# A change to a kernel

A Trainium2 kernel in raw Bass. Each change is traced through the code before it is run; then its result is given, and at the end why.

## The inputs

From the reference program:

~~~python
kernel_name = 'mk_adaln_d1_jaxref_r8_2d99ca'
_drawn_inputs = setup_inputs
def setup_inputs(seed: int=0):
    np.random.seed(seed)
    _w = jnp.asarray
    def _L0_attn_setup():
        import jax, jax.numpy as jnp
        import numpy as np
        B, S, D = (2, 256, 128)
        H = 16
        DK = 128
        DV = 128
        EPS = 1e-05
        key = jax.random.key(seed)
        k1, k2, k3, k4 = jax.random.split(key, 4)
        x = jax.random.normal(k1, (B, S, D), dtype=jnp.float32)
        Wq = jax.random.normal(k2, (DK, D), dtype=jnp.float32) * 0.02
        Wk = jax.random.normal(k3, (DK, D), dtype=jnp.float32) * 0.02
        Wv = jax.random.normal(k4, (DV, D), dtype=jnp.float32) * 0.02
        return {'x': x, 'Wq': Wq, 'Wk': Wk, 'Wv': Wv}
    _L0_attn_in = _L0_attn_setup()
    def _L0_ffn_setup():
        import jax, jax.numpy as jnp
        import numpy as np
        B, S, D, H, E, K = (2, 256, 128, 256, 8, 2)
        key = jax.random.key(seed)
        ks = jax.random.split(key, 8)
        s_in = 1.0 / np.sqrt(D)
        s_hid = 1.0 / np.sqrt(H)
        return {'x': jax.random.normal(ks[0], (B, S, D), dtype=jnp.float32), 'w1': jax.random.normal(ks[1], (E, D, H), dtype=jnp.float32) * s_in, 'b1': jax.random.normal(ks[2], (E, H), dtype=jnp.float32) * 0.01, 'w2': jax.random.normal(ks[3], (E, D, H), dtype=jnp.float32) * s_in, 'b2': jax.random.normal(ks[4], (E, H), dtype=jnp.float32) * 0.01, 'w3': jax.random.normal(ks[5], (E, H, D), dtype=jnp.float32) * s_hid, 'b3': jax.random.normal(ks[6], (E, D), dtype=jnp.float32) * 0.01, 'gate_w': jax.random.normal(ks[7], (D, E), dtype=jnp.float32) * s_in}
    _L0_ffn_in = _L0_ffn_setup()
    _L0_c = _w((lambda *s: np.random.randn(*s).astype(np.float32) * 0.05)(16, 128))
    _L0_wmod = _w((lambda *s: np.random.randn(*s).astype(np.float32) * 0.05)(128, 6 * 128) * 128 ** (-0.5))
    _d = {'L0_attn_x': _L0_attn_in['x'], 'L0_attn_Wq': _L0_attn_in['Wq'], 'L0_attn_Wk': _L0_attn_in['Wk'], 'L0_attn_Wv': _L0_attn_in['Wv'], 'L0_ffn_w1': _L0_ffn_in['w1'], 'L0_ffn_b1': _L0_ffn_in['b1'], 'L0_ffn_w2': _L0_ffn_in['w2'], 'L0_ffn_b2': _L0_ffn_in['b2'], 'L0_ffn_w3': _L0_ffn_in['w3'], 'L0_ffn_b3': _L0_ffn_in['b3'], 'L0_ffn_gate_w': _L0_ffn_in['gate_w'], 'L0_c': _L0_c, 'L0_wmod': _L0_wmod}
    _x0 = _d['L0_attn_x']
    _d['L0_attn_x'] = jax.random.normal(jax.random.fold_in(jax.random.key(seed), 1), (16, 512, 128), dtype=_x0.dtype)
    del _x0
    return _d
def setup_inputs(seed=0):
    import zlib
    import numpy as np
    out = dict(_drawn_inputs(seed))
    spreads = {}
    factors = {'L0_attn_Wq': 8.0,
     'L0_attn_Wk': 8.0,
     'L0_attn_Wv': 8.0,
     'L0_ffn_b1': 50.381,
     'L0_ffn_b2': 53.035,
     'L0_ffn_b3': 30.673}
    for name, (base, spread) in spreads.items():
        noise = np.random.default_rng([zlib.crc32(name.encode()), seed]).standard_normal(out[name].shape)
        drawn = base * np.exp(spread * noise) if base else spread * noise
        out[name] = jnp.asarray(drawn.astype(out[name].dtype))
    for name, factor in factors.items():
        out[name] = (out[name] * factor).astype(out[name].dtype)
    return out
~~~

## The kernel

This version passes the check below. Parts that the changes do not touch are left out, as marked.

~~~python
from contextlib import ExitStack
import numpy as np
import concourse.bass as bass
from concourse import mybir
F32 = mybir.dt.float32
BF16 = mybir.dt.bfloat16
F32R = mybir.dt.float32r
U32 = mybir.dt.uint32
I32 = mybir.dt.int32
ALU = mybir.AluOpType
ACT = mybir.ActivationFunctionType
AX_X = mybir.AxisListType.X
P = 128
NB, S, D = 16, 512, 128
HEADS, DK = 16, 8
G = D // DK
TOK = S // HEADS
PARTS = 3
Q_SLOTS = ((0, 3, 0), (3, 2, 1), (5, 1, 2))
K_SLOTS = (0, 3), (3, 2), (5, 1)
ROWS = 6 * DK
HALF = 64
N8 = HEADS // 2
QUADS = 16
STEPS = 4 * QUADS
LAG = 13
LOADS = 2 * len(Q_SLOTS)
MOVES = 2
PAIR = 2 * TOK
MCOLS = 32
BUFS = 3
TT = S // P
E, HID = 8, 256
HC = HID // P
EPS = 1e-5
GROUPS = ((0, 12), (12, 16))
BLK = 512
BT = BLK // P
BLOCKS = [((last - first) * S * 2 + E * (BLK - 1)) // BLK for first, last in GROUPS]
CAPS = [(last - first) * S + BLK for first, last in GROUPS]
BASES = [sum(E * cap for cap in CAPS[:g]) for g in range(len(GROUPS))]
SPARE = sum(E * cap for cap in CAPS)
WIDE = D + 2
AT_W, AT_TOKEN = D, D + 1
IDLE_TOKEN = 2 * NB * S
IDLE = 16
IDLE_STEP = 2 * 2 * TT
RING = 7
Y_RING = 4
W3B = HC * D + 2 * HC
TWO_ONES = 0x3F803F80
DMA = 16
def misc_uses(b):
    uses = [
        (0, "x_turn", b + 1, 0), (1, "max_rows", b - 1, 1), (2, "q", b + 1, 0), (3, "k", b + 1, 0),
        (4, "v", b + 1, 0), (5, "h_turn", b - 3, 0), (7, "logits", b - 3, 0), (8, "mean", b - 2, 0),
        (9, "max_rows", b, 0), (10, "var", b - 2, 0), (12, "pos", b - 3, 0), (15, "z_turn", b - 2, 0),
    ]
    if b == NB:
        uses = sorted(uses + [(3, "count", 0, 0)])
    return [u for u in uses if 0 <= u[2] < NB]
def misc_table():
    order = [("x_turn", 0, 0), ("q", 0, 0), ("k", 0, 0), ("v", 0, 0)]
    for b in range(NB + 1):
        order += [u[1:] for u in misc_uses(b)]
    order += [
        ("h_turn", 14, 0), ("logits", 14, 0), ("mean", 15, 0), ("pos", 14, 0), ("var", 15, 0), ("z_turn", 15, 0),
        ("h_turn", 15, 0), ("logits", 15, 0), ("pos", 15, 0), ("count", 1, 0),
    ]
    return {u: n for n, u in enumerate(order)}
MISC = misc_table()
def misc_index(what, b, g=0):
    return MISC[(what, b, g)]
def group_of(f):
    return 0 if f < GROUPS[0][1] else 1
def head(group, h):
    return h % 2, 2 * group + h // 2
def build(nc, x, wqT, wkT, wvT, w1, b1T, w2, b2T, w3, b3, gate_w, cT, wmod, out):
    ctx = ExitStack()
    with ctx:
        def sb(name, shape, dt=F32):
            return ctx.enter_context(nc.sbuf_tensor(name, shape, dt))
        def sem(name):
            return ctx.enter_context(nc.semaphore(name))
        def dram(name, shape, dt=F32):
            return nc.dram_tensor(name, shape, dt, kind="Internal").ap()
# ... lines 87 to 102 left out
        before = sb("before", [P, P])
# ... lines 104 to 117 left out
        mod = sb("mod", [P, 6, NB])
# ... lines 119 to 125 left out
        x_in = sb("x_in", [P, TT, D])
        x_stats = sb("x_stats", [P, TT, 6])
        x_mv = sb("x_mv", [P, TT, 2])
        x_ve = sb("x_ve", [P, TT])
        x_rstd = sb("x_rstd", [P, TT])
        x_shift = sb("x_shift", [P, TT])
        x_norm = sb("x_norm", [P, TT, D])
# ... lines 133 to 143 left out
        max_rows = sb("max_rows", [PARTS * MCOLS, P], BF16)
# ... lines 145 to 155 left out
        y_mean = sb("y_mean", [P, 1])
# ... lines 157 to 160 left out
        y_rstd = sb("y_rstd", [P, 1])
        y_scale = sb("y_scale", [P, 1])
# ... lines 163 to 175 left out
        logits = sb("logits", [P, TT, E])
# ... lines 177 to 207 left out
        with ExitStack() as attention:
            for i in range(BUFS):
                Qt.append(attention.enter_context(nc.sbuf_tensor(f"Qt{i}", [P, N8, S], BF16)))
                Kt.append(attention.enter_context(nc.sbuf_tensor(f"Kt{i}", [P, N8, S], BF16)))
# ... lines 212 to 232 left out
        bank = [ctx.enter_context(nc.psum_tensor(f"bank{i}", [P, S], F32)) for i in range(8)]
# ... lines 234 to 260 left out
        s_misc_full = sem("s_misc_full")
        s_misc_read = sem("s_misc_read")
        s_x_in = sem("s_x_in")
        s_x_stats = sem("s_x_stats")
        s_x_mv = sem("s_x_mv")
        s_x_ve = sem("s_x_ve")
        s_x_rstd = sem("s_x_rstd")
        s_x_shift = sem("s_x_shift")
        s_x_norm = sem("s_x_norm")
# ... lines 270 to 275 left out
        s_q_landed = sem("s_q_landed")
        s_k_landed = sem("s_k_landed")
        s_v_relaid = sem("s_v_relaid")
        s_v_loaded = sem("s_v_loaded")
# ... lines 280 to 300 left out
        s_y_rstd = sem("s_y_rstd")
        s_y_scale = sem("s_y_scale")
        s_y_shift = sem("s_y_shift")
        s_z = sem("s_z")
# ... lines 305 to 354 left out
        def over_stages(eng, stage):
            for b in range(NB + 1):
                stage(b, b % 2)
        def b_is(b, n):
            return isinstance(b, int) and b == n
        def has(b, first, last):
            return not isinstance(b, int) or first <= b <= last
        def later(b, n=1):
            return not isinstance(b, int) or b >= n
        N_CONST = 17
        TABLE = 15
        N_BLOCKS = sum(BLOCKS)
        def block_at_n(n):
            g = 0 if n < BLOCKS[0] else 1
            return g, n - sum(BLOCKS[:g])
        def scattered(eng, n):
            eng.wait_ge(s_y_scattered[n % Y_RING], (n // Y_RING + 1) * BT * DMA)
        def wait_apart(eng, semaphore, value):
            eng.wait_ge(semaphore, value)
        def split(eng, src, rest, parts, done, k):
            eng.tensor_copy(parts[:, 0], src).then_inc(done[0], 1)
            eng.wait_ge(done[0], k + 1)
            eng.tensor_tensor(rest, src, parts[:, 0], ALU.subtract).then_inc(done[1], 1)
            wait_apart(eng, done[1], k + 1)
            eng.tensor_copy(parts[:, 1], rest).then_inc(done[2], 1)
            eng.wait_ge(done[2], k + 1)
            eng.tensor_tensor(parts[:, 2], rest, parts[:, 1], ALU.subtract).then_inc(done[3], 1)
        def set_ones(eng, buf, done):
            for first in (32, HALF + 32):
# ... lines 384 to 386 left out
        def _(sp):
# ... lines 388 to 390 left out
            ):
                sp.dma_start(dst, src).then_inc(s_w, DMA)
            def x_load(b):
                if later(b):
                    wait_apart(sp, s_x_norm, TT * b)
                sp.dma_start(x_in[:], x[b].rearrange("(t p) c -> p t c", p=P)).then_inc(s_x_in, DMA)
            def front_store(b, what):
                if what == "x_turn":
                    wait_apart(sp, s_misc_read, misc_index("x_turn", b) + 1)
                    sp.dma_start(h_dram[b], hT[:]).then_inc(s_h_stored, DMA)
                if what == "q":
                    sp.wait_ge(s_split_q[3], b + 1)
                    for i in range(PARTS):
                        sp.dma_start(q_dram[i].rearrange("d n g s -> g d n s"),
                                     q_parts[:, i].rearrange("c (n s) -> c n s", s=TOK)).then_inc(s_q_stored, DMA)
                if what == "k":
                    sp.wait_ge(s_split_k[3], b + 1)
                    for i in range(PARTS):
                        sp.dma_start(k_dram[i].rearrange("d n g s -> g d n s"),
                                     k_parts[:, i].rearrange("c (n s) -> c n s", s=TOK)).then_inc(s_k_stored, DMA)
                if what == "v":
                    sp.wait_ge(s_misc_read, misc_index("v", b) + 1)
                    sp.dma_start(v_dram.rearrange("(t p) c -> p t c", p=P), v_f[:]).then_inc(s_v_stored, DMA)
            def q_load(b):
                buf = b % BUFS
                if b >= BUFS:
                    sp.wait_ge(s_b, (b - BUFS + 1) * STEPS)
                elif b:
                    sp.wait_ge(s_w_rest, 2)
                sp.wait_ge(s_q_stored, (b + 1) * PARTS * DMA)
                for a in range(2):
                    for slot, count, part in Q_SLOTS:
                        row = HALF * a + DK * slot
                        sp.dma_start(Qt[buf][row:row + DK * count].rearrange("r n q -> r (n q)"),
                                     q_dram[part:part + 1, :, N8 * a:N8 * a + N8]
                                     .rearrange("i d n g s -> i d (n g s)")
                                     .broadcast_to([count, DK, N8 * S])).then_inc(s_q_landed, DMA)
            def k_load(b):
                buf = b % BUFS
                if b >= BUFS:
                    sp.wait_ge(s_b, (b - BUFS + 1) * STEPS)
                elif b == 0:
                    sp.wait_ge(s_clear, 3)
                else:
                    sp.wait_ge(s_clear_odd, 2 * b)
                    sp.wait_ge(s_b3_stored, DMA)
                sp.wait_ge(s_k_stored, (b + 1) * PARTS * DMA)
                for a in range(2):
                    for slot, count in K_SLOTS:
                        row = HALF * a + DK * slot
                        sp.dma_start(Kt[buf][row:row + DK * count].rearrange("r n q -> r (n q)"),
                                     k_dram[0:count, :, N8 * a:N8 * a + N8]
                                     .rearrange("j d n g s -> (j d) (n g s)")).then_inc(s_k_landed, DMA)
            def v_load(b):
                if later(b):
                    wait_apart(sp, s_v_relaid, b)
                sp.wait_ge(s_v_stored, (b + 1) * DMA)
                for g in range(4):
                    sp.dma_start(
                        v_land[32 * g:32 * g + TOK].rearrange("p (n i) d -> p n (i d)", n=HEADS),
                        v_dram.rearrange("(n p) (g w) -> g p n w", p=TOK, g=4)[g]).then_inc(s_v_loaded, DMA)
            def back_load(b, par):
                if later(b):
                    sp.wait_ge(s_y, b)
                wait_apart(sp, s_h_stored, (b + 1) * DMA)
                sp.dma_start(h_back[:], h_dram[b]).then_inc(s_back, DMA)
                for i in range(2):
                    sp.wait_ge(s_o_stored[i], (b + 1) * 2 * DMA)
                for a in range(2):
                    for i in range(2):
                        row = 32 * (a + 2 * i)
                        sp.dma_start(den[HALF * a:HALF * a + HALF, TOK * i:TOK * i + TOK],
                                     o_dram[par, row + DK].rearrange("j (g s) -> j g s", s=TOK))\
                            .then_inc(s_den, DMA)
                for a in range(2):
                    for i in range(2):
                        row = 32 * (a + 2 * i)
                        sp.dma_start(num[:, 2 * a + i],
                                     o_dram[par, row:row + DK].rearrange("d j (g s) -> g d j s", s=TOK))\
                            .then_inc(s_back, DMA)
            def inv_store(b, par):
                sp.wait_ge(s_inv, b + 1)
                sp.dma_start(inv_dram[par].rearrange("g (k x) -> k g x", x=PAIR), inv[:]).then_inc(s_inv_stored, DMA)
            def inv_load(b, par):
                sp.wait_ge(s_inv_stored, (b + 1) * DMA)
                sp.dma_start(den_inv[:], inv_dram[par].rearrange("(g o) s -> g o s", o=1).broadcast_to([G, DK, S]))\
                   .then_inc(s_back, DMA)
            def x_back_load(b):
                if later(b):
                    wait_apart(sp, s_misc_read, misc_index("z_turn", b - 1) + 1)
                sp.dma_start(x_back[:], x[b].rearrange("(t p) c -> p t c", p=P)).then_inc(s_x_back, DMA)
            def x2_store(b):
                wait_apart(sp, s_misc_read, misc_index("z_turn", b) + 1)
                sp.dma_start(x2_dram[b].rearrange("(t p) c -> p t c", p=P), x2_out[:]).then_inc(s_x2_stored, DMA)
            def mod_load(f):
                if f >= 2:
                    sp.wait_ge(s_h_row, 2 * (f - 1))
                elif f == 0:
                    sp.wait_ge(s_mod_stored, DMA)
                sp.dma_start(mod_all[:, f % 2].rearrange("p j c -> p (j c)"), mod_dram[f:f + 1]
                             .broadcast_to([P, 3 * D])).then_inc(s_mod_all[f % 2], DMA)
            def idle_fill(k):
                sp.wait_ge(s_idle_row, k + 2)
                first = SPARE + IDLE_STEP * P * k
                sp.dma_start(rows_dram[first:first + IDLE_STEP * P].rearrange("(p j) c -> p (j c)", p=P),
                             rows[:].rearrange("p f k t c -> p (f k t c)")).then_inc(s_idle_filled, DMA)
            def idle_store(g):
                sp.wait_ge(s_table, TABLE * (g + 1))
                for e in range(E):
                    at = sp.value_load(idle_at[g][0:1, e:e + 1], min_val=0, max_val=SPARE)
                    idle = SPARE + e * BLK
                    sp.dma_start(rows_dram[bass.ds(at, BLK)], rows_dram[idle:idle + BLK]).then_inc(s_idle, DMA)
            def group_ready(g):
                for par in range(2):
                    count = sum(1 for f in range(GROUPS[g][1]) if f % 2 == par)
                    sp.wait_ge(s_scattered[par], 2 * TT * count * DMA)
                sp.wait_ge(s_idle, E * (g + 1) * DMA)
            def row_load(n):
# ... lines 509 to 531 left out
                sp.dma_start(y2_in[:, b % 2].rearrange("p t k c -> p t (k c)"),
                             y2_dram[2 * S * b:2 * S * (b + 1)].rearrange("(t p k) c -> p t (k c)", p=P, k=2))\
                    .then_inc(s_y2_in[b % 2], DMA)
            def f_store(b):
                sp.wait_ge(s_fin, b + 1)
                sp.dma_start(out[b].rearrange("(t p) c -> p t c", p=P), y_out[:, b % 2]).then_inc(s_out[b % 2], DMA)
            def stage(b, par):
                if has(b, 0, NB - 3):
                    x_load(b + 2)
                if has(b, 2, NB + 1):
                    x_back_load(b - 2)
                if has(b, 3, NB + 2):
                    x2_store(b - 3)
                    mod_load(b - 3)
                if has(b, 0, NB - 2):
                    front_store(b + 1, "x_turn")
                if b in (1, 2):
                    idle_fill(2 * b - 2)
                if has(b, 2, NB + 1):
                    inv_store(b - 2, par)
                    inv_load(b - 2, par)
                if b == NB:
                    idle_store(0)
                if has(b, 0, NB - 2):
                    front_store(b + 1, "q")
                    front_store(b + 1, "v")
                    q_load(b + 1)
                    front_store(b + 1, "k")
                    v_load(b + 1)
                    k_load(b + 1)
                if has(b, 1, NB):
                    back_load(b - 1, 1 - par)
                if b in (1, 2):
                    idle_fill(2 * b - 1)
            x_load(0)
            for dst, src in ((w_raw[0], w1), (w_raw[1], w2)):
                sp.dma_start(dst, src.rearrange("e i h -> i e h")).then_inc(s_expert_w, DMA)
            for c in range(HC):
                sp.dma_start(w3b_all[:, :, c * D:(c + 1) * D], w3[:, c * P:(c + 1) * P].rearrange("e p d -> p e d"))\
                    .then_inc(s_expert_w, DMA)
# ... lines 572 to 614 left out
        def _(pool):
# ... lines 616 to 644 left out
            pool.affine_select(out=first_e[:], in_=first_e[:], compare_op=ALU.is_ge, fill=0.0, base=0,
                               pattern=[[1, E], [-1, E]], channel_multiplier=0).then_inc(s_first_e, 1)
            def split_q(b):
                wait_apart(pool, s_misc_read, misc_index("q", b) + 1)
                if later(b):
                    wait_apart(pool, s_q_stored, b * PARTS * DMA)
                split(pool, q_f[:], q_rest[:], q_parts, s_split_q, b)
            def split_k(b):
                wait_apart(pool, s_misc_read, misc_index("k", b) + 1)
                if later(b):
                    wait_apart(pool, s_k_stored, b * PARTS * DMA)
                split(pool, k_f[:], k_rest[:], k_parts, s_split_k, b)
            def split_max(b, side):
                n = 2 * b + side
                pool.wait_ge(s_max, (n + 1) * STEPS // 2)
                if n:
                    pool.wait_ge(s_misc_full, misc_index("max_rows", (n - 1) // 2, (n - 1) % 2) + 1)
                split(pool, neg_max[:, side], max_rest[:], max_parts[:].rearrange("p a i n -> p i a n"), s_split_max, n)
            def relay_v(b, par):
                wait_apart(pool, s_v_loaded, (b + 1) * 4 * DMA)
                if later(b, 2):
                    wait_apart(pool, s_pv, (b - 1) * QUADS)
                pool.tensor_copy(Vt[:, par, :, 0:DK], v_land[:]).then_inc(s_v_relaid, 1)
            def x_power(b):
                pool.wait_ge(s_x_ve, b + 1)
                pool.tensor_tensor(x_rstd[:], x_ve[:], neg_half[:], ALU.pow).then_inc(s_x_rstd, 1)
            def y_power(b):
                pool.wait_ge(s_misc_read, misc_index("var", b) + 1)
                pool.tensor_tensor(y_rstd[:], y_ve[:], neg_half[:, 0:1], ALU.pow).then_inc(s_y_rstd, 1)
            def add_h(b):
                pool.wait_ge(s_back, (b + 1) * 6 * DMA)
                for a in range(2):
                    half = slice(S // 2 * a, S // 2 * (a + 1))
                    pool.tensor_tensor(attn[:, half].rearrange("p (j i s) -> p j i s", j=4, i=2),
                                       num[:, 2 * a:2 * a + 2].rearrange("p i (j s) -> p j i s", s=TOK),
                                       den_inv[:, half].rearrange("p (j i s) -> p j i s", j=4, i=2), ALU.mult)\
                        .then_inc(s_attn, 1)
                pool.wait_ge(s_attn, 2 * (b + 1))
                if later(b):
                    pool.wait_ge(s_z, b)
                pool.tensor_tensor(y[:], attn[:], h_back[:], ALU.add).then_inc(s_y, 1)
            def front_power(f):
                pool.wait_ge(s_f_ve, f + 1)
                pool.tensor_tensor(f_rstd[:], f_ve[:], neg_half[:], ALU.pow).then_inc(s_f_rstd, 1)
            def front_rows(f):
                par = f % 2
                front_power(f)
                pool.wait_ge(s_f_rstd, f + 1)
                pool.tensor_tensor(f_shift[:], f_mv[:, :, 0], f_rstd[:], ALU.mult).then_inc(s_f_shift, 1)
                pool.wait_ge(s_f_shift, f + 1)
                for t in range(TT):
                    pool.tensor_scalar(f_norm[:, t], x2_out[:, t], f_rstd[:, t:t + 1], f_shift[:, t:t + 1],
                                       ALU.mult, ALU.subtract).then_inc(s_f_norm, 1)
                pool.wait_ge(s_f_norm, TT * (f + 1))
                pool.wait_ge(s_mod_all[par], (f // 2 + 1) * DMA)
                pool.tensor_tensor(f_scaled[:], f_norm[:], mod_all[:, par, 1].unsqueeze(1).broadcast_to([P, TT, D]),
                                   ALU.mult).then_inc(s_f_scaled, 1)
                pool.wait_ge(s_f_scaled, f + 1)
                if f >= 2:
                    pool.wait_ge(s_scattered[par], 2 * TT * (f // 2) * DMA)
                else:
                    pool.wait_ge(s_idle_filled, IDLE * BLK // (IDLE_STEP * P) * DMA)
                for k in range(2):
                    pool.tensor_tensor(rows[:, par, k, :, 0:D], f_scaled[:],
                                       mod_all[:, par, 0].unsqueeze(1).broadcast_to([P, TT, D]), ALU.add)\
                        .then_inc(s_h_row, 1)
                tokens(f)
# ... lines 712 to 717 left out
            def idle_rows(k):
                pool.wait_ge(s_idle_row, 1)
                if k:
                    pool.wait_ge(s_idle_filled, k * DMA)
                pool.iota(rows[:].rearrange("p f k t c -> p (f k t) c")[:, :, AT_TOKEN].bitcast(I32), [[1, IDLE_STEP]],
                          base=IDLE_TOKEN + IDLE_STEP * P * k, channel_multiplier=IDLE_STEP).then_inc(s_idle_row, 1)
            def front_hits(f):
                par = f % 2
                starts = f in (first for first, last in GROUPS)
                pool.wait_ge(s_pick, 2 * (f + 1))
                if f:
                    pool.wait_ge(s_misc_full, misc_index("pos", f - 1) + 1)
                pool.tensor_tensor(hits[:], pick[:, 0], pick[:, 1], ALU.add).then_inc(s_hits, 1)
                pool.wait_ge(s_hits, f + 1)
                if starts:
                    pool.tensor_copy(ahead[:, par, 0], region[:, group_of(f)]).then_inc(s_ahead, 1)
                else:
                    pool.tensor_copy(ahead[:, par, 0], in_all[:, group_of(f)]).then_inc(s_ahead, 1)
                for t in range(1, TT + 1):
                    pool.wait_ge(s_ahead, (TT + 1) * f + t)
                    to = ahead[:, par, t] if t < TT else in_all[:, group_of(f)]
                    pool.tensor_tensor(to, ahead[:, par, t - 1], hits[:, t - 1], ALU.add).then_inc(s_ahead, 1)
                pool.wait_ge(s_ahead, (TT + 1) * (f + 1))
            def front_slots(f):
                par = f % 2
                pool.wait_ge(s_slot_f, f + 1)
                if f:
                    pool.wait_ge(s_scattered[1 - par], 2 * TT * ((f + 1) // 2) * DMA)
                pool.tensor_copy(slot[:], slot_f[:]).then_inc(s_slot, 1)
                pool.wait_ge(s_score, 3 * (f + 1))
                pool.tensor_copy(rows[:, par, :, :, AT_W], score[:]).then_inc(s_w_col, 1)
                pool.wait_ge(s_slot, f + 1)
                pool.wait_ge(s_w_col, f + 1)
                pool.wait_ge(s_h_row, 2 * (f + 1))
                pool.wait_ge(s_token, 2 * (f + 1))
            def scatter(f, k):
                for t in range(TT):
                    pool.indirect_dma_start(rows_dram, bass.IndirectOffsetOnAxis(ap=slot[:, k, t:t + 1], axis=0),
                                            rows[:, f % 2, k, t], None).then_inc(s_scattered[f % 2], DMA)
            def stage(b, par):
                if has(b, 1, NB):
                    split_max(b - 1, 1)
                if has(b, 0, NB - 1):
                    relay_v(b, par)
                if has(b, 4, NB):
                    scatter(b - 4, 1)
                if has(b, 3, NB):
                    front_rows(b - 3)
                if b in (1, 2):
                    idle_rows(2 * b - 2)
                if has(b, 0, NB - 2):
                    split_q(b + 1)
                if has(b, 2, NB + 1):
                    add_h(b - 2)
                if has(b, 0, NB - 2):
                    split_k(b + 1)
                if b in (1, 2):
                    idle_rows(2 * b - 1)
                if has(b, 0, NB - 1):
                    split_max(b, 0)
                if has(b, 3, NB):
                    front_hits(b - 3)
                if has(b, 0, NB - 3):
                    x_power(b + 2)
                if has(b, 2, NB + 1):
                    y_power(b - 2)
                if has(b, 3, NB):
                    front_slots(b - 3)
                    scatter(b - 3, 0)
            x_power(0)
            pool.wait_ge(s_x_rstd, 1)
            set_ones(pool, 1, s_clear_odd)
            set_ones(pool, 2, s_clear_odd)
# ... lines 791 to 820 left out
        def _(dve):
# ... lines 822 to 826 left out
            def modulation():
# ... lines 828 to 835 left out
                link(dve.tensor_scalar(mod_abs[:], mod_abs[:], 0.25, None, ALU.max))
                dve.tensor_tensor(gates, mod_sign[:], mod_abs[:], ALU.mult).then_inc(s_mod, 1)
                dve.wait_ge(s_mod_turn, 1)
                dve.tensor_copy(mod_rows[:].rearrange("b j c -> b (j c)"), misc[0:NB, 0:3 * D]).then_inc(s_mod_rows, 1)
            def aggregate(st, mv, ve, k, s_st, s_mv, s_ve):
                wait_apart(dve, s_st, TT * (k + 1))
                for t in range(TT):
                    dve.bn_aggr(mv[:, t], st[:, t]).then_inc(s_mv, 1)
                dve.wait_ge(s_mv, TT * (k + 1))
                dve.tensor_scalar(ve[:], mv[:, :, 1], EPS, None, ALU.add).then_inc(s_ve, 1)
            def front_stats(b, tiles):
                if tiles[0] == 0:
                    dve.wait_ge(s_x_in, (b + 1) * DMA)
                for t in tiles:
                    dve.bn_stats(x_stats[:, t], x_in[:, t]).then_inc(s_x_stats, 1)
            def front_shift(b):
                dve.wait_ge(s_x_rstd, b + 1)
                if later(b):
                    dve.wait_ge(s_x_norm, TT * b)
                dve.scalar_tensor_tensor(x_shift[:], x_mv[:, :, 0], -1.0, x_rstd[:], ALU.mult, ALU.mult)\
                    .then_inc(s_x_shift, 1)
            def maxima(b, r):
                g, c = r // 4, r % 4
                side = g // 2
                if r % 8 == 0 and b >= 1:
                    dve.wait_ge(s_split_max[3], 2 * b + side - 1)
                for h in range(4):
                    a, n = head(g, h)
                    m = b * STEPS + 4 * r + h
                    col = 4 * (n % 4) + c
                    dve.wait_ge(s_a, m + 1)
                    dve.tensor_reduce(neg_max[:, side, a, col:col + 1], score_a[m % 3][:],
                                      AX_X, ALU.max, negate=True).then_inc(s_max, 1)
            def end_inv(b):
                dve.wait_ge(s_den, (b + 1) * 4 * DMA)
                if later(b):
                    dve.wait_ge(s_inv_stored, b * DMA)
                dve.reciprocal(inv[:], den[:]).then_inc(s_inv, 1)
            def end_stats(b):
                dve.wait_ge(s_y, b + 1)
                dve.bn_stats(y_stats[:], y[:]).then_inc(s_y_stats, 1)
                wait_apart(dve, s_y_stats, b + 1)
                dve.bn_aggr(y_mv[:], y_stats[:]).then_inc(s_y_mv, 1)
            def end_dev(b):
                dve.wait_ge(s_misc_full, misc_index("mean", b) + 1)
                dve.tensor_copy(y_mean[:], misc[:, 0:1]).then_inc(s_misc_read, 1)
                dve.wait_ge(s_misc_read, misc_index("mean", b) + 1)
                dve.tensor_tensor(y_dev[:], y_mv[:, 0:1], y_mean[:], ALU.subtract).then_inc(s_y_dev, 1)
                dve.wait_ge(s_y_dev, b + 1)
                dve.tensor_tensor(y_dev2[:], y_dev[:], y_dev[:], ALU.mult).then_inc(s_y_dev2, 1)
                dve.wait_ge(s_y_dev2, b + 1)
                dve.tensor_tensor(y_sq[:], y_dev2[:], y_mv[:, 1:2], ALU.add).then_inc(s_y_sq, 1)
            def end_var(b):
                dve.wait_ge(s_misc_full, misc_index("var", b) + 1)
                dve.tensor_scalar(y_ve[:], misc[:, 0:1], EPS, None, ALU.add).then_inc(s_misc_read, 1)
            def end_shift(b):
                dve.wait_ge(s_y_rstd, b + 1)
                if later(b):
                    dve.wait_ge(s_z, b)
                dve.tensor_tensor(y_scale[:], mod[:, 2, bass.ds(b, 1)], y_rstd[:], ALU.mult).then_inc(s_y_scale, 1)
                dve.wait_ge(s_y_scale, b + 1)
                dve.scalar_tensor_tensor(y_shift[:], y_mean[:], -1.0, y_scale[:], ALU.mult, ALU.mult)\
                    .then_inc(s_y_shift, 1)
            def end_x2(b):
                dve.wait_ge(s_misc_full, misc_index("z_turn", b) + 1)
                if later(b):
                    dve.wait_ge(s_x2_stored, b * DMA)
# ... lines 903 to 906 left out
            def front_x2(f):
                dve.wait_ge(s_misc_read, misc_index("z_turn", f) + 1)
                for t in range(TT):
                    dve.bn_stats(f_stats[:, t], x2_out[:, t]).then_inc(s_f_stats, 1)
# ... lines 911 to 913 left out
            def front_rows(f):
                par = f % 2
                dve.wait_ge(s_f_norm, TT * (f + 1))
                dve.wait_ge(s_mod_all[par], (f // 2 + 1) * DMA)
                dve.tensor_tensor(f_scaled[:], f_norm[:], mod_all[:, par, 1].unsqueeze(1).broadcast_to([P, TT, D]),
                                  ALU.mult).then_inc(s_f_scaled, 1)
                dve.wait_ge(s_f_scaled, f + 1)
                dve.wait_ge(s_scattered[par], 2 * TT * (f // 2) * DMA)
                dve.tensor_tensor(rows[:, par, 0, :, 0:D], f_scaled[:],
                                  mod_all[:, par, 0].unsqueeze(1).broadcast_to([P, TT, D]), ALU.add).then_inc(s_h_row, 1)
            def front_shift2(f):
                dve.wait_ge(s_f_rstd, f + 1)
                dve.scalar_tensor_tensor(f_shift[:], f_mv[:, :, 0], -1.0, f_rstd[:], ALU.mult, ALU.mult).then_inc(s_f_shift, 1)
# ... lines 927 to 956 left out
            def front_score(f):
                dve.wait_ge(s_gap_exp, f + 1)
                dve.tensor_scalar(gap_sum[:], gap_exp[:], 1.0, None, ALU.add).then_inc(s_score, 1)
                dve.wait_ge(s_score, 3 * f + 1)
                if f:
                    dve.wait_ge(s_w_col, f)
                dve.reciprocal(score[:, 0], gap_sum[:]).then_inc(s_score, 1)
                dve.wait_ge(s_score, 3 * f + 2)
                dve.tensor_tensor(score[:, 1], gap_exp[:], score[:, 0], ALU.mult).then_inc(s_score, 1)
            def front_place(f):
                dve.wait_ge(s_misc_full, misc_index("pos", f) + 1)
                dve.tensor_tensor(placed[:], pick[:], misc[:, 0:TT * E].rearrange("p (t e) -> p t e", e=E)
                                  .unsqueeze(1).broadcast_to([P, 2, TT, E]), ALU.mult).then_inc(s_misc_read, 1)
                dve.wait_ge(s_misc_read, misc_index("pos", f) + 1)
                if f:
                    dve.wait_ge(s_slot, f)
                dve.tensor_reduce(slot_f[:], placed[:], AX_X, ALU.add).then_inc(s_slot_f, 1)
            def table(g):
# ... lines 975 to 983 left out
                put(dve.tensor_copy(idle_at[g][:], misc[0:1, 0:E]))
                dve.tensor_tensor(n_f[:], misc[0:1, 0:E], region[0:1, g], ALU.subtract).then_inc(s_misc_read, 1)
                dve.wait_ge(s_misc_read, misc_index("count", g) + 1)
                put(dve.tensor_scalar(n_i[:], n_f[:], float(BLK - 1), None, ALU.add))
                put(dve.tensor_scalar(blocks_i[:], n_i[:], 9, None, ALU.logical_shift_right))
# ... lines 989 to 1004 left out
            def stage(b, par):
                for r in range(QUADS):
                    if b == NB and r == 4:
                        table(0)
                    if has(b, 3, NB):
                        if r == 0:
                            front_x2(b - 3)
                        if r == 8:
                            front_top(b - 3)
                        if r == 9:
                            front_pick(b - 3)
                        if r == 11:
                            front_score(b - 3)
                        if r == 13:
                            front_place(b - 3)
                    if has(b, 0, NB - 3):
                        if r in (8, 9):
                            front_stats(b + 2, range(2 * (r - 8), 2 * (r - 8) + 2))
                        if r == 10:
                            aggregate(x_stats, x_mv, x_ve, b + 2, s_x_stats, s_x_mv, s_x_ve)
                        if r == 13:
                            front_shift(b + 2)
                    if has(b, 2, NB + 1):
                        if r == 2:
                            end_inv(b - 2)
                        if r == 7:
                            end_stats(b - 2)
                        if r == 9:
                            end_dev(b - 2)
                        if r == 11:
                            end_var(b - 2)
                        if r == 13:
                            end_shift(b - 2)
                    if has(b, 0, NB - 1):
                        maxima(b, r)
                    if r == 15 and has(b, 2, NB + 1):
                        end_x2(b - 2)
            def first_front():
                modulation()
# ... lines 1044 to 1048 left out
            set_ones(dve, 0, s_clear)
            dve.wait_ge(s_misc_read, misc_index("q", 0) + 1)
            split(dve, q_f[:], q_rest[:], q_parts, s_split_q, 0)
            dve.wait_ge(s_misc_read, misc_index("k", 0) + 1)
            split(dve, k_f[:], k_rest[:], k_parts, s_split_k, 0)
            front_stats(1, range(TT))
# ... lines 1055 to 1126 left out
        def _(act):
# ... lines 1128 to 1130 left out
            def evacuate(what, b, g=0):
                act.wait_ge(s_misc_full, misc_index(what, b, g) + 1)
                if what == "x_turn":
                    if later(b):
                        act.wait_ge(s_h_stored, b * DMA)
                    ins = act.activation(hT[:], misc[:], ACT.Identity, bias=mod[:, 0, bass.ds(b, 1)],
                                         scale=mod[:, 1, bass.ds(b, 1)])
                if what == "q":
                    if later(b):
                        act.wait_ge(s_split_q[1], b)
                    ins = act.activation(q_f[:], misc[:], ACT.Copy)
                if what == "k":
                    if later(b):
                        act.wait_ge(s_split_k[1], b)
                    ins = act.activation(k_f[:], misc[:], ACT.Copy)
                if what == "v":
                    if later(b):
                        act.wait_ge(s_v_stored, b * DMA)
                    ins = act.activation(v_f[:].rearrange("p t c -> p (t c)"), misc[:], ACT.Copy)
                if what == "max_rows":
                    if g or later(b):
                        act.wait_ge(s_max_moved, (2 * b + g) * MOVES * DMA)
                    ins = act.activation(max_rows[:], misc_bf[0:PARTS * MCOLS, 0:P], ACT.Copy)
                if what == "h_turn":
                    if later(b):
                        act.wait_ge(s_misc_full, misc_index("logits", b - 1) + 1)
                    ins = act.activation(h2T[:], misc[:], ACT.Copy)
                ins.then_inc(s_misc_read, 1)
            def front_norm(b, tiles):
                if tiles[0] == 0:
                    act.wait_ge(s_x_shift, b + 1)
                    if later(b):
                        act.wait_ge(s_misc_full, misc_index("x_turn", b - 1) + 1)
                for t in tiles:
                    act.activation(x_norm[:, t], x_in[:, t], ACT.Identity, bias=x_shift[:, t:t + 1],
                                   scale=x_rstd[:, t:t + 1]).then_inc(s_x_norm, 1)
            def end_z(b):
                act.wait_ge(s_y_shift, b + 1)
                if later(b):
                    act.wait_ge(s_misc_full, misc_index("z_turn", b - 1) + 1)
                act.activation(z[:], y[:], ACT.Identity, bias=y_shift[:], scale=y_scale[:]).then_inc(s_z, 1)
            def max_move(b, side):
                act.wait_ge(s_misc_read, misc_index("max_rows", b, side) + 1)
                for a in range(2):
                    row, at = HALF * a + ROWS, PARTS * MCOLS // 2 * a
                    act.dma_start(Qt[b % BUFS][row:row + PARTS, 4 * side:4 * side + 4]
                                  .rearrange("i n (c p) -> i (n c) p", p=P),
                                  max_rows[at:at + PARTS * MCOLS // 2]).then_inc(s_max_moved, DMA)
            def exps(b, j, halfway):
                if j >= 2 or later(b):
# ... lines 1181 to 1192 left out
            def o_store(b, g):
                act.wait_ge(s_o, 4 * b + g + 1)
                act.dma_start(o_dram[b % 2, :, g], o_sb[:, g % 2]).then_inc(s_o_stored[g % 2], DMA)
            def front_gap(f):
                act.wait_ge(s_gap, f + 1)
                if f:
                    act.wait_ge(s_score, 3 * f)
                act.activation(gap_exp[:], top_gap[:], ACT.Exp, scale=-1.0).then_inc(s_gap_exp, 1)
            def stage(b, par):
                def before(r):
                    for q, what, ub, g in misc_uses(b):
                        if q == r - 1 and what in ("x_turn", "q", "k", "v", "max_rows", "h_turn"):
                            evacuate(what, ub, g)
                    if r in (14, 15) and has(b, 0, NB - 3):
                        front_norm(b + 2, (2 * (r - 14), 2 * (r - 14) + 1))
                    if r == 14 and has(b, 2, NB):
                        end_z(b - 2)
                    if r == 10 and has(b, 3, NB):
                        front_gap(b - 3)
                def halfway(r):
                    for q, what, ub, g in misc_uses(b):
                        if q == r - 1 and what == "max_rows":
                            max_move(ub, g)
                    done = r - 1 + QUADS - LAG
                    if 1 <= r <= LAG + 1 and done % 4 == 0 and has(b, 1, NB):
                        o_store(b - 1, done // 4 - 1)
                for r in range(QUADS):
                    before(r)
                    if r < LAG and has(b, 1, NB):
                        exps(b - 1, r + QUADS - LAG, lambda: halfway(r))
                    elif r >= LAG and has(b, 0, NB - 1):
                        exps(b, r - LAG, lambda: halfway(r))
                    else:
                        halfway(r)
                    if r <= LAG and (r + QUADS - LAG) % 4 == 0 and has(b, 1, NB):
                        copy_o(b - 1, (r + QUADS - LAG) // 4 - 1)
# ... lines 1229 to 1392 left out
            def stage(b, par):
                for r in range(QUADS):
                    for h in range(4):
                        if has(b, 0, NB - 1):
                            pass_a(b, r, h)
                        if r < LAG and has(b, 1, NB):
                            pass_b(b - 1, r + QUADS - LAG, h)
                        if r >= LAG and has(b, 0, NB - 1):
                            pass_b(b, r - LAG, h)
                        if h == 1:
                            for q, what, ub, g in misc_uses(b):
                                if q == r:
                                    fill(what, ub, g)
                    if r <= LAG and has(b, 1, NB):
                        values(b - 1, 1 - par, r + QUADS - LAG - 1)
                    if r > LAG and has(b, 0, NB - 1):
                        values(b, par, r - LAG - 1)
# ... lines 1410 to 1468 left out
def kernel(**inputs):
# ... lines 1470 to 1481 left out
    args = {n[3:]: nc.dram_tensor(n, v.shape, F32, kind="ExternalInput").ap() for n, v in laid.items()}
    args["out"] = nc.dram_tensor("out", (NB, S, D), F32, kind="ExternalOutput").ap()
# ... lines 1484 to 1486 left out
~~~

## The check

Each version is built for the chip and then run in the instruction-level simulator with its race detector on. The run must end, and the outputs must be finite and agree with the reference within bounds. A version can fail by a data race, a semaphore race, a deadlock, NaN or inf, wrong values, a read of memory that it has not written, or a refusal by the build. The simulator fills memory that was never written with NaN and refuses most reads of bytes that still belong to an earlier tile.

## Change 1, to the kernel above

~~~diff
--- before.py
+++ after.py
@@ -50,15 +50,20 @@
 W3B = HC * D + 2 * HC
 TWO_ONES = 0x3F803F80
 DMA = 16
+FRONT = ("x_turn", "q", "k", "v")
 def misc_uses(b):
     uses = [
-        (0, "x_turn", b + 1, 0), (1, "max_rows", b - 1, 1), (2, "q", b + 1, 0), (3, "k", b + 1, 0),
-        (4, "v", b + 1, 0), (5, "h_turn", b - 3, 0), (7, "logits", b - 3, 0), (8, "mean", b - 2, 0),
-        (9, "max_rows", b, 0), (10, "var", b - 2, 0), (12, "pos", b - 3, 0), (15, "z_turn", b - 2, 0),
+        (1, "max_rows", b - 1, 1), (5, "h_turn", b - 3, 0), (7, "logits", b - 3, 0), (12, "pos", b - 3, 0), (8, "mean", b - 2, 0),
+        (9, "max_rows", b, 0), (10, "var", b - 2, 0), (15, "z_turn", b - 2, 0),
     ]
+    uses += [(q, what, b + 2, 0) for q, what in ((3, "x_turn"), (4, "q"), (6, "k"), (11, "v"))]
+    if b == 0:
+        uses = [u for u in uses if u[2] == 0]
+        uses += [(q, what, 1, 0) for q, what in enumerate(FRONT)]
+        uses += [(q, what, 2, 0) for q, what in zip((6, 7, 8, 11), FRONT)]
     if b == NB:
-        uses = sorted(uses + [(3, "count", 0, 0)])
-    return [u for u in uses if 0 <= u[2] < NB]
+        uses.append((3, "count", 0, 0))
+    return sorted(u for u in uses if 0 <= u[2] < NB)
 def misc_table():
     order = [("x_turn", 0, 0), ("q", 0, 0), ("k", 0, 0), ("v", 0, 0)]
     for b in range(NB + 1):
@@ -400,16 +405,19 @@
                     sp.dma_start(h_dram[b], hT[:]).then_inc(s_h_stored, DMA)
                 if what == "q":
                     sp.wait_ge(s_split_q[3], b + 1)
+                    sp.wait_ge(s_q_landed, b * LOADS * DMA)
                     for i in range(PARTS):
                         sp.dma_start(q_dram[i].rearrange("d n g s -> g d n s"),
                                      q_parts[:, i].rearrange("c (n s) -> c n s", s=TOK)).then_inc(s_q_stored, DMA)
                 if what == "k":
                     sp.wait_ge(s_split_k[3], b + 1)
+                    sp.wait_ge(s_k_landed, b * LOADS * DMA)
                     for i in range(PARTS):
                         sp.dma_start(k_dram[i].rearrange("d n g s -> g d n s"),
                                      k_parts[:, i].rearrange("c (n s) -> c n s", s=TOK)).then_inc(s_k_stored, DMA)
                 if what == "v":
                     sp.wait_ge(s_misc_read, misc_index("v", b) + 1)
+                    sp.wait_ge(s_v_loaded, b * 4 * DMA)
                     sp.dma_start(v_dram.rearrange("(t p) c -> p t c", p=P), v_f[:]).then_inc(s_v_stored, DMA)
             def q_load(b):
                 buf = b % BUFS
@@ -535,33 +543,41 @@
             def f_store(b):
                 sp.wait_ge(s_fin, b + 1)
                 sp.dma_start(out[b].rearrange("(t p) c -> p t c", p=P), y_out[:, b % 2]).then_inc(s_out[b % 2], DMA)
+            def front(b):
+                for what in FRONT:
+                    front_store(b, what)
+            def loads(b):
+                q_load(b)
+                v_load(b)
+                k_load(b)
             def stage(b, par):
-                if has(b, 0, NB - 3):
-                    x_load(b + 2)
+                if b == 0:
+                    x_load(2)
+                    front(1)
+                    loads(1)
                 if has(b, 2, NB + 1):
                     x_back_load(b - 2)
                 if has(b, 3, NB + 2):
                     x2_store(b - 3)
                     mod_load(b - 3)
-                if has(b, 0, NB - 2):
-                    front_store(b + 1, "x_turn")
-                if b in (1, 2):
-                    idle_fill(2 * b - 2)
+                if has(b, 1, NB - 2):
+                    q_load(b + 1)
+                    v_load(b + 1)
+                if has(b, 0, NB - 4):
+                    x_load(b + 3)
                 if has(b, 2, NB + 1):
                     inv_store(b - 2, par)
                     inv_load(b - 2, par)
+                if has(b, 1, NB - 2):
+                    k_load(b + 1)
                 if b == NB:
                     idle_store(0)
-                if has(b, 0, NB - 2):
-                    front_store(b + 1, "q")
-                    front_store(b + 1, "v")
-                    q_load(b + 1)
-                    front_store(b + 1, "k")
-                    v_load(b + 1)
-                    k_load(b + 1)
+                if has(b, 0, NB - 3):
+                    front(b + 2)
                 if has(b, 1, NB):
                     back_load(b - 1, 1 - par)
                 if b in (1, 2):
+                    idle_fill(2 * b - 2)
                     idle_fill(2 * b - 1)
             x_load(0)
             for dst, src in ((w_raw[0], w1), (w_raw[1], w2)):
@@ -668,9 +684,24 @@
             def x_power(b):
                 pool.wait_ge(s_x_ve, b + 1)
                 pool.tensor_tensor(x_rstd[:], x_ve[:], neg_half[:], ALU.pow).then_inc(s_x_rstd, 1)
+            def x_normal(b):
+                pool.wait_ge(s_x_rstd, b + 1)
+                pool.wait_ge(s_misc_full, misc_index("x_turn", b - 1) + 1)
+                for t in range(TT):
+                    pool.tensor_scalar(x_norm[:, t], x_in[:, t], x_mv[:, t, 0:1], x_rstd[:, t:t + 1],
+                                       ALU.subtract, ALU.mult).then_inc(s_x_norm, 1)
             def y_power(b):
                 pool.wait_ge(s_misc_read, misc_index("var", b) + 1)
                 pool.tensor_tensor(y_rstd[:], y_ve[:], neg_half[:, 0:1], ALU.pow).then_inc(s_y_rstd, 1)
+            def y_normal(b):
+                pool.wait_ge(s_y_rstd, b + 1)
+                if b:
+                    pool.wait_ge(s_z, b)
+                pool.tensor_tensor(y_scale[:], mod[:, 2, b:b + 1], y_rstd[:], ALU.mult).then_inc(s_y_scale, 1)
+                pool.wait_ge(s_y_scale, b + 1)
+                if b:
+                    pool.wait_ge(s_misc_full, misc_index("z_turn", b - 1) + 1)
+                pool.tensor_scalar(z[:], y[:], y_mean[:], y_scale[:], ALU.subtract, ALU.mult).then_inc(s_z, 1)
             def add_h(b):
                 pool.wait_ge(s_back, (b + 1) * 6 * DMA)
                 for a in range(2):
@@ -765,22 +796,32 @@
                     front_rows(b - 3)
                 if b in (1, 2):
                     idle_rows(2 * b - 2)
-                if has(b, 0, NB - 2):
-                    split_q(b + 1)
+                if b == 0:
+                    split_q(1)
+                    split_k(1)
+                    x_power(2)
+                    x_normal(2)
+                if has(b, 1, NB - 3):
+                    split_q(b + 2)
                 if has(b, 2, NB + 1):
                     add_h(b - 2)
-                if has(b, 0, NB - 2):
-                    split_k(b + 1)
+                if has(b, 1, NB - 3):
+                    split_k(b + 2)
                 if b in (1, 2):
                     idle_rows(2 * b - 1)
                 if has(b, 0, NB - 1):
                     split_max(b, 0)
+                if b == 0:
+                    split_q(2)
+                    split_k(2)
                 if has(b, 3, NB):
                     front_hits(b - 3)
-                if has(b, 0, NB - 3):
-                    x_power(b + 2)
+                if has(b, 0, NB - 4):
+                    x_power(b + 3)
+                    x_normal(b + 3)
                 if has(b, 2, NB + 1):
                     y_power(b - 2)
+                    y_normal(b - 2)
                 if has(b, 3, NB):
                     front_slots(b - 3)
                     scatter(b - 3, 0)
@@ -846,11 +887,13 @@
             def front_stats(b, tiles):
                 if tiles[0] == 0:
                     dve.wait_ge(s_x_in, (b + 1) * DMA)
+                    if b >= 2:
+                        dve.wait_ge(s_x_norm, TT * b)
                 for t in tiles:
                     dve.bn_stats(x_stats[:, t], x_in[:, t]).then_inc(s_x_stats, 1)
             def front_shift(b):
                 dve.wait_ge(s_x_rstd, b + 1)
-                if later(b):
+                if b:
                     dve.wait_ge(s_x_norm, TT * b)
                 dve.scalar_tensor_tensor(x_shift[:], x_mv[:, :, 0], -1.0, x_rstd[:], ALU.mult, ALU.mult)\
                     .then_inc(s_x_shift, 1)
@@ -878,6 +921,8 @@
                 dve.bn_aggr(y_mv[:], y_stats[:]).then_inc(s_y_mv, 1)
             def end_dev(b):
                 dve.wait_ge(s_misc_full, misc_index("mean", b) + 1)
+                if b:
+                    dve.wait_ge(s_z, b)
                 dve.tensor_copy(y_mean[:], misc[:, 0:1]).then_inc(s_misc_read, 1)
                 dve.wait_ge(s_misc_read, misc_index("mean", b) + 1)
                 dve.tensor_tensor(y_dev[:], y_mv[:, 0:1], y_mean[:], ALU.subtract).then_inc(s_y_dev, 1)
@@ -1017,13 +1062,14 @@
                             front_score(b - 3)
                         if r == 13:
                             front_place(b - 3)
-                    if has(b, 0, NB - 3):
+                    if b == 0 and r == 2:
+                        front_stats(2, range(TT))
+                        aggregate(x_stats, x_mv, x_ve, 2, s_x_stats, s_x_mv, s_x_ve)
+                    if has(b, 0, NB - 4):
                         if r in (8, 9):
-                            front_stats(b + 2, range(2 * (r - 8), 2 * (r - 8) + 2))
+                            front_stats(b + 3, range(2 * (r - 8), 2 * (r - 8) + 2))
                         if r == 10:
-                            aggregate(x_stats, x_mv, x_ve, b + 2, s_x_stats, s_x_mv, s_x_ve)
-                        if r == 13:
-                            front_shift(b + 2)
+                            aggregate(x_stats, x_mv, x_ve, b + 3, s_x_stats, s_x_mv, s_x_ve)
                     if has(b, 2, NB + 1):
                         if r == 2:
                             end_inv(b - 2)
@@ -1033,8 +1079,6 @@
                             end_dev(b - 2)
                         if r == 11:
                             end_var(b - 2)
-                        if r == 13:
-                            end_shift(b - 2)
                     if has(b, 0, NB - 1):
                         maxima(b, r)
                     if r == 15 and has(b, 2, NB + 1):
@@ -1165,7 +1209,7 @@
                     act.activation(x_norm[:, t], x_in[:, t], ACT.Identity, bias=x_shift[:, t:t + 1],
                                    scale=x_rstd[:, t:t + 1]).then_inc(s_x_norm, 1)
             def end_z(b):
-                act.wait_ge(s_y_shift, b + 1)
+                act.wait_ge(s_y_shift, 1)
                 if later(b):
                     act.wait_ge(s_misc_full, misc_index("z_turn", b - 1) + 1)
                 act.activation(z[:], y[:], ACT.Identity, bias=y_shift[:], scale=y_scale[:]).then_inc(s_z, 1)
@@ -1203,10 +1247,6 @@
                     for q, what, ub, g in misc_uses(b):
                         if q == r - 1 and what in ("x_turn", "q", "k", "v", "max_rows", "h_turn"):
                             evacuate(what, ub, g)
-                    if r in (14, 15) and has(b, 0, NB - 3):
-                        front_norm(b + 2, (2 * (r - 14), 2 * (r - 14) + 1))
-                    if r == 14 and has(b, 2, NB):
-                        end_z(b - 2)
                     if r == 10 and has(b, 3, NB):
                         front_gap(b - 3)
                 def halfway(r):
~~~

### Trace

**Step 1. The hunks in order.**
- `misc_uses`: front uses move to `b + 2` at r = 3, 4, 6, 11. Stage 0 carries tiles 1 and 2. This reorders `MISC`, the use order of the `misc` bank.
- `front_store`: new waits on `s_q_landed`, `s_k_landed`, `s_v_loaded` before `q_dram`, `k_dram`, `v_dram` are rewritten.
- SP `stage`: loads and stores are reordered. `front(b + 2)` stands late, and `idle_fill(2 * b - 2)` moves from before the front stores to after `back_load`.
- Pool: new `x_normal` (writes `x_norm`, `s_x_norm`) and `y_normal` (writes `y_scale`, `z`; `s_y_scale`, `s_z`). Splits move to `b + 2`.
- DVE: `front_stats` waits on `s_x_norm`, `end_dev` on `s_z`. Stats move to `b + 3`. `front_shift` and `end_shift` leave the stage.
- ACT: `end_z` waits for `s_y_shift` 1. `front_norm` and `end_z` leave the stage.

**Step 2. The misc order.** Stage 0 gives x_turn1@0, q1@1, k1@2, v1@3, x_turn2@6, q2@7, k2@8, max_rows(0,0)@9, v2@11. Stage 1 gives max_rows(0,1)@1, x_turn3@3, q3@4, k3@6, max_rows(1,0)@9, v3@11. Stage 16 has no front use, since 18 is filtered, and keeps count@3. Each key appears once, so the table and the issue order agree.

**Step 3. DRAM rewrites.** Can `q_dram` be overwritten while tile b-1 is still being read? `q_load(b - 1)` issues six DMAs (`LOADS` = 6), and the store of tile b waits `b * LOADS * DMA`, the full count for tiles 0..b-1. K is the same. V has four loads and waits `b * 4 * DMA`. The Trainium skill's DMA page makes the full completion count the sign that the data landed, so these close.

**Step 4. x_norm on Pool.** `x_normal(2)` waits `s_x_rstd` 3 and x_turn(1) full before writing `x_norm`, so its old readers are done. `x_mv` comes from DVE ahead of `s_x_ve`, which `x_power` waits for. Could DVE overwrite `x_mv` too early? `front_stats(3)` waits `s_x_norm` 12, after `x_normal(2)`. `x_load(3)` waits for the same 12 before replacing `x_in`. Subtract then mult equals the old scale and bias form. All operands are SBUF, legal for Pool, and the scalars are `[P, 1]`. This closes.

**Step 5. z on Pool.** `y_normal(b)` waits `s_z` b, then `s_y_scale` b+1, then z_turn(b-1) full. `y_mean` is protected by `end_dev`'s `s_z` wait. `y` is rewritten by `add_h` only after `s_z` b. Pool covers tiles 0..14 in stages 2..16. The last tile lies in lines that are left out. `end_z` waiting for `s_y_shift` 1 fits a single DVE increment there, but that call is not seen.

**Step 6. Stage 0 progress.** Pool does split_max none, `relay_v(0)`, `split_q(1)`, `split_k(1)`, `x_power(2)`, `x_normal(2)`, `split_max(0,0)`, `split_q(2)`, `split_k(2)`. DVE runs `aggregate` for tile 2 at r = 2, before x_turn2@6 needs it. SP runs `front(1)`, `loads(1)`, `x_load(3)`, `front(2)`. Of the splits, `evacuate("q", 2)` needs only `s_split_q[1]` at 2, from `split_q(1)`. max_rows(0,0)@9 needs `split_max(0,0)`, and that does not wait for tile 2's splits. `x_power(3)` needs DVE r = 10, which comes freely. No cycle appears here.

**Step 7. Stage 1 and the idle rows.** Is the moved `idle_fill(0)` still reachable when Pool needs it? Pool's order at b = 1 is: `split_max(0, 1)`, `relay_v(1)`, `idle_rows(0)`, `split_q(3)`, `split_k(3)`, `idle_rows(1)`, `split_max(1, 0)`.
- `idle_rows(1)` executes `pool.wait_ge(s_idle_filled, k * DMA)` with k = 1, value 16. The only printed increment is in `idle_fill`, and the first comes from `idle_fill(0)`.
- SP's order at b = 1 is: `q_load(2)`, `v_load(2)`, `x_load(4)`, `k_load(2)`, `front(3)`, `back_load(0, 0)`, `idle_fill(0)`, `idle_fill(1)`. These waits are in SP's own program order.
- `front_store(3, "v")` waits `misc_index("v", 3) + 1` on `s_misc_read`. By step 2, v3@11 comes after max_rows(1,0)@9, and ACT's evacuation of v3 waits on `s_misc_full` past that entry.
- max_rows(1,0) is a turn of the parts that `split_max(1, 0)` writes. Pool has not issued that call, because it stands in `idle_rows(1)`.

**Step 8. Testing that cycle.** `fill` is left out, so its wait for `s_split_max` is not printed. Could PE fill max_rows(1,0) early? It must read `max_parts` of n = 2, which only Pool's `split_max(1, 0)` produces. A fill without that wait would be a race or a stale read in the passing kernel too, so the wait is implied by use.

A second printed block sits on the same path. `back_load(0)` waits `s_o_stored[i]` at 2 * DMA = 32 for both i, so it needs `o_store(0, 3)`. In ACT's `halfway`, done = r + 2, so group 3 comes when done = 16, at r = 14. That follows `before(10)`, where `evacuate("max_rows", 1, 0)` waits for its `misc` entry on the same in-order ACT. SP therefore cannot reach `idle_fill(0)` before the max_rows(1,0) fill by either route.

In the earlier order, `idle_fill(2 * b - 2)` stood after `front_store(b + 1, "x_turn")` and before `back_load`, with v2 at r = 4 of stage 1. It depended on neither r = 9 nor r = 14.

**Step 9. Other increments.** Four fills are expected: `IDLE * BLK // (IDLE_STEP * P)` = 8192 / 2048 = 4, all from `idle_fill`. `s_idle_filled` gets nothing else in the printed lines. The cycle is fixed by program order and does not depend on timing.

**Step 10. Weighing.** The cycle is Pool `idle_rows(1)` → SP `idle_fill(0)` → `front_store(3, "v")` and `back_load(0)` → ACT and PE past max_rows(1,0) → Pool `split_max(1, 0)`, which stands behind `idle_rows(1)`. It is met in stage 1 on every schedule. The stage 0 accesses checked are ordered, so no earlier race is found. The forecast is that the run stops in a deadlock during stage 1.

Verdict before the run: it deadlocks (chance of passing: 3 in 100).

### Result

The version deadlocked.

~~~text
DeadlockException: Deadlock detected!
simulate(): machine quiescent with 55 timeline(s) still parked — deadlock:
  core 0 I-14813: parked on SemWait { wait: SyncWait { sync_type: semaphore, id: 151, ant_name: Some("s_split_max3"), wait_mode: sem_ge_imm, wait_value: Some(3), wait_reg: None }, receive_overhead_ns: 29 }
  core 0 I-202: parked on SemWait { wait: SyncWait { sync_type: semaphore, id: 122, ant_name: Some("s_misc_read"), wait_mode: sem_ge_imm, wait_value: Some(19), wait_reg: None }, receive_overhead_ns: 0 }
  core 0 I-2875: parked on SemWait { wait: SyncWait { sync_type: semaphore, id: 207, ant_name: Some("s_idle_filled"), wait
~~~

## Trying a fix

Steps 7 and 10 found this cycle: the parked s_idle_filled wait fits Pool's idle_rows(1). By the new table v3 has index 18, so s_misc_read 19 is SP's front_store(3, "v"). The s_split_max3 wait for 3 is likely PE's left-out fill of max_rows(1,0). The message is cut.

~~~diff
--- before.py
+++ after.py
@@ -571,4 +571,6 @@
                 if has(b, 1, NB - 2):
                     k_load(b + 1)
+                if b in (1, 2):
+                    idle_fill(2 * b - 2)
                 if b == NB:
                     idle_store(0)
@@ -578,5 +580,4 @@
                     back_load(b - 1, 1 - par)
                 if b in (1, 2):
-                    idle_fill(2 * b - 2)
                     idle_fill(2 * b - 1)
             x_load(0)
~~~

In stage 1 idle_fill(0) now follows k_load(2), whose printed waits need nothing past Pool's idle_rows(0). In stage 2 idle_fill(2) follows inv_load(0), so add_h(0) can run before idle_rows(3). Both precede the v store held by max_rows. The four fills stay in order and keep their count of 64. The risk is a second fault in later stages or in the left-out finish, which the deadlock hid. Chance of passing: 77 in 100.

The patched version passed the check.

The pass confirms that the moved line removes the cycle and that no further fault appears up to the end of the run in the simulator; the patched version was not run on a chip. It cures the fault: the same line also frees `idle_rows(3)` in stage 2. Tile 3's x_turn store now waits behind `idle_rows(0)`, and tile 4's behind `idle_rows(2)`. The forecast's second fault did not appear. The fill of max_rows(1,0) was a guess at left-out lines.

## Why change 1 failed

The rule comes from the code: an issuing engine's waits run in program order, and an increment queued behind a wait that depends on it never comes.

In stage 1 of the first kernel `idle_fill(0)` followed only `x_load(3)` and the x_turn store of tile 2, and preceded `back_load`. `idle_fill(1)` may stay last, because nothing in stage 1 waits for it.

A chip would hang too (not run), since the cycle lies in program order and no timing opens it.

The trace in hindsight. The forecast was right, and by the real cause. Steps 7 and 8 decided it. Step 8's second block also recounts: `done` is r + 2, so group 3 is stored at r = 14, and `back_load(0)` waits for 32. Step 9's count of 4 fills holds. Step 1 is wrong in one detail: the old `idle_fill(2 * b - 2)` stood after the x_turn store and before the q, v and k stores, as step 8 says, not before all the front stores.

Step 8 rested on the left-out `fill` for the wait on `split_max(1, 0)`; the parked semaphores agree with it. Step 5 rested on left-out lines for the last tile. The patched version's pass settles that doubt for the simulator, together with the new DRAM waits and the Pool `x_norm` and `z` writes of steps 3 to 5.

To carry over. When stores or fills are reordered on an issuing queue, take each increment moved later, find the engine that waits for it, and check that no wait now ahead of it needs work standing behind that engine's wait.
